# A change to a kernel

A Trainium2 kernel in raw Bass for eight cores. Each change is traced through the code before it is run; then its result is given, and at the end why.

## The inputs

From the reference program:

~~~python
kernel_name = 'mk_seq_preln_d1_jaxref_r4_5c32e5'
_drawn_inputs = setup_inputs
def setup_inputs(seed: int=0):
    np.random.seed(seed)
    _w = jnp.asarray
    def _L0_attn_setup():
        import jax, jax.numpy as jnp
        import numpy as np
        B, T, D, C = (4, 2048, 256, 64)
        key = jax.random.key(seed)
        k1, k2, k3 = jax.random.split(key, 3)
        out = jax.random.normal(k1, (B, T, D), jnp.float32)
        W_write = jax.random.normal(k2, (D, D), jnp.float32) / np.float32(np.sqrt(D))
        W_read = jax.random.normal(k3, (D, D), jnp.float32) / np.float32(np.sqrt(D))
        decay = jnp.float32(4.6)
        log_alpha = jnp.log(jnp.float32(0.03))
        return {'out': out, 'W_write': W_write, 'W_read': W_read, 'decay': decay, 'log_alpha': log_alpha}
    _L0_attn_in = _L0_attn_setup()
    def _L0_ffn_setup():
        import jax, jax.numpy as jnp
        import numpy as np
        HID = 256
        INTER = 1024
        RDIM = 128
        HEADS = 4
        NUM_EXPERTS = 4096
        NUM_KEYS = 128
        TOPK = 8
        B, T = (2, 512)
        key = jax.random.key(seed)
        ks = jax.random.split(key, 8)
        s = lambda fan_in: 1.0 / np.sqrt(fan_in)
        return {'hidden_states': jax.random.normal(ks[0], (B, T, HID), jnp.float32), 'Wq': jax.random.normal(ks[1], (HEADS * RDIM, HID), jnp.float32) * s(HID), 'keys': jax.random.normal(ks[2], (HEADS, NUM_KEYS, 2, RDIM // 2), jnp.float32) * s(RDIM // 2), 'down_embed': jax.random.normal(ks[3], (NUM_EXPERTS, HID), jnp.float32) * 0.02, 'up_embed': jax.random.normal(ks[4], (NUM_EXPERTS, HID), jnp.float32) * 0.02, 'Wg': jax.random.normal(ks[5], (INTER, HID), jnp.float32) * s(HID), 'Wu': jax.random.normal(ks[6], (INTER, HID), jnp.float32) * s(HID), 'Wd': jax.random.normal(ks[7], (HID, INTER), jnp.float32) * s(INTER)}
    _L0_ffn_in = _L0_ffn_setup()
    _d = {'L0_attn_out': _L0_attn_in['out'], 'L0_attn_W_write': _L0_attn_in['W_write'], 'L0_attn_W_read': _L0_attn_in['W_read'], 'L0_attn_decay': _L0_attn_in['decay'], 'L0_attn_log_alpha': _L0_attn_in['log_alpha'], 'L0_ffn_Wq': _L0_ffn_in['Wq'], 'L0_ffn_keys': _L0_ffn_in['keys'], 'L0_ffn_down_embed': _L0_ffn_in['down_embed'], 'L0_ffn_up_embed': _L0_ffn_in['up_embed'], 'L0_ffn_Wg': _L0_ffn_in['Wg'], 'L0_ffn_Wu': _L0_ffn_in['Wu'], 'L0_ffn_Wd': _L0_ffn_in['Wd']}
    _x0 = _d['L0_attn_out']
    _d['L0_attn_out'] = jax.random.normal(jax.random.fold_in(jax.random.key(seed), 1), (8, 512, 256), dtype=_x0.dtype)
    del _x0
    return _d
def setup_inputs(seed=0):
    import zlib
    import numpy as np
    out = dict(_drawn_inputs(seed))
    spreads = {}
    factors = {'L0_ffn_Wq': 8.0, 'L0_ffn_keys': 8.0, 'L0_ffn_down_embed': 8.0, 'L0_ffn_up_embed': 8.0}
    for name, (base, spread) in spreads.items():
        noise = np.random.default_rng([zlib.crc32(name.encode()), seed]).standard_normal(out[name].shape)
        drawn = base * np.exp(spread * noise) if base else spread * noise
        out[name] = jnp.asarray(drawn.astype(out[name].dtype))
    for name, factor in factors.items():
        out[name] = (out[name] * factor).astype(out[name].dtype)
    return out
~~~

## The kernel

This version passes the check below. Parts that the changes do not touch are left out, as marked.

~~~python
from contextlib import ExitStack
import concourse.bass as bass
from concourse import mybir
ALU = mybir.AluOpType
ACT = mybir.ActivationFunctionType
F32, F16, BF16, I32, U32 = mybir.dt.float32, mybir.dt.float16, mybir.dt.bfloat16, mybir.dt.int32, mybir.dt.uint32
AX_X = mybir.AxisListType.X
NCORES = 8
P = 128
T, D = 512, 256
NQ = T // P
KC = D // P
INTER = 1024
NIC = INTER // P
HEADS, NK, TOPK, HALF = 4, 128, 8, 64
PICKS = HEADS * TOPK
NE = 4096
NI = NE // P
EPS = 1e-5
X_SCALE = 2.0 ** 10
W_SCALE = 2.0 ** 14
P_SCALE = 2.0 ** 12
HALVES = ((0, 0), (0, 1), (1, 0))
EXPONENT = 0x7F800000
PIECE = 1024
NPIECE = 2 * KC * NE // PIECE
NDOWN = NPIECE // 2
BLOCKS = NI // NDOWN
NCHUNK = 4
CHUNK = P // NCHUNK
BUILD = CHUNK // 2
QUARTER = CHUNK // 4
NQUARTER = P // QUARTER
def dense_kernel(nc, x, wwrite, wreadT, scalars, wq, keys, down, up, wg, wu, wd,
                 ident_d, diffs_d, causal_d, iota_d, rank_d, umask_d, out):
    ctx = ExitStack()
    with ctx:
        def sbuf(name, cols, dt=F32):
            return ctx.enter_context(nc.sbuf_tensor(name, [P, cols], dt))
        sems = {}
        def sem(name):
            if name not in sems:
                sems[name] = ctx.enter_context(nc.semaphore(name))
            return sems[name]
        class Region:
            def __init__(self, whole, start=0):
                self.whole, self.at = whole, start
            def take(self, n, dt=F32):
                words = n if dt in (F32, I32, U32) else n // 2
                v = self.whole[:, self.at:self.at + words]
                self.at += words
                assert self.at <= self.whole.shape[1], self.at
                return v if dt == F32 else v.bitcast(dt)
# ... lines 54 to 56 left out
        def down_w(s, k, i):
            at = k * BLOCKS * P + (i % BLOCKS) * P
            return parts[:, i // BLOCKS, s, at:at + P]
        def up_w(s, i):
            at = (i % BLOCKS) * D
            return parts[:, NDOWN + i // BLOCKS, s, at:at + D]
# ... lines 63 to 67 left out
        att = [a.take(T - P * s) for s in range(NQ)]
        decay_tab = a.take(T)
        wc = a.take(KC * D).rearrange("p (k d) -> p k d", k=KC)
        x2n = a.take(NQ * D).rearrange("p (q d) -> p q d", q=NQ)
# ... lines 72 to 77 left out
        BLOCKS_RAW = s.at // T
        e = Region(zone, s.at)
        wq_sb = e.take(8 * D)[0:HALF].rearrange("p (g d) -> p g d", g=8)
        keys_sb = e.take(8 * NK)[0:HALF].rearrange("p (g k) -> p g k", g=8)
        ww_sb = e.take(KC * D).rearrange("p (k d) -> p k d", k=KC)
        wr_sb = e.take(KC * D).rearrange("p (k d) -> p k d", k=KC)
        diffs = e.take(T)
# ... lines 85 to 99 left out
        def a_rows(n, part, g):
            at = (part * BUILD + g) * NI
            return a_sb[:, n, :, at:at + NI]
# ... lines 103 to 106 left out
        xperm = s.take(NCHUNK * D).rearrange("p (c d) -> p c d", c=NCHUNK)
        P_LATE = s.at
        p_late = [s.take(NI // 2 * QUARTER * NQ).rearrange("p (i t) -> p i t", i=NI // 2) for _ in range(4)]
        NSCALED = 3
        VECTOR_SCALED = 8
        scaled_sb = sbuf("scaled", NSCALED * PIECE)
        scaled = scaled_sb[:, :].rearrange("p (n c) -> p n c", c=PIECE)
        squared = [scaled[:, n].bitcast(BF16) for n in (0, 1, 0, 2, 2, 2)]
        squared += [late[:, P_LATE + n * PIECE:P_LATE + (n + 1) * PIECE].bitcast(BF16) for n in (0, 1, 0)]
        small = sbuf("small", 6000)
        s = Region(small)
        x2s = s.take(2 * KC * T, F16).rearrange("p (s k t) -> p s k t", s=2, k=KC)
        x1 = s.take(NQ * D).rearrange("p (q d) -> p q d", q=NQ)
        p_late += [x1[:, 2 * n:2 * n + 2].rearrange("p q d -> p (q d)").rearrange("p (i t) -> p i t", i=NI // 2) for n in range(2)]
        top = s.take(2 * NQ * HEADS * TOPK).rearrange("p (g q h k) -> p g q h k", g=2, q=NQ, h=HEADS)
        topi = s.take(2 * NQ * HEADS * TOPK, U32).rearrange("p (g q h k) -> p g q h k", g=2, q=NQ, h=HEADS)
        comb = s.take(HEADS * 64).rearrange("p (h a b) -> p h a b", h=HEADS, a=TOPK)
        best = s.take(NQ * PICKS).rearrange("p (q h k) -> p q h k", q=NQ, h=HEADS)
        besti = s.take(NQ * PICKS, U32)
        rank_of = [s.take(NQ * PICKS, U32) for _ in range(2)]
        pick = [v.bitcast(F32) for v in rank_of]
        topf = s.take(2 * NQ * HEADS * TOPK).rearrange("p (g c r) -> p g c r", g=2, r=8)
        past = s.take(NQ * PICKS)
        esub = s.take(NQ * PICKS)
        esum = s.take(NQ * HEADS)
        table = s.take(3 * NQ * PICKS).rearrange("p (n c) -> p n c", n=3)
        tab16 = s.take(4 * P, F16).rearrange("p (n t) -> p n t", n=4)
        hit_i = s.take(BUILD * NI, F16).rearrange("p (g i) -> p g i", g=BUILD)
        hit_p = s.take(2 * BUILD * NI, F16).rearrange("p (s g i) -> p s g i", s=2, g=BUILD)
        stats = s.take(NQ * 6).rearrange("p (q n) -> p q n", q=NQ)
        mv = s.take(NQ * 2).rearrange("p (q n) -> p q n", q=NQ)
        half_var, std, r0, r1, step, shift = (s.take(NQ) for _ in range(6))
        ident = s.take(P)
        iota = s.take(P, F16)
        rank = s.take(TOPK)
        umask = s.take(NQ)
        scal = s.take(96)
        warm = s.take(P + 512, F16)
        psum = ctx.enter_context(nc.psum_tensor("psum", [P, 8 * 512], F32))
        def bank(n, count=1):
            return psum[:, 512 * n:512 * (n + count)]
        PAIR = (0, 4, 6, 2)
        SCORE_BANK = (4, 5, 0, 1)
        FOLD_BANK = (6, 7, 0, 1)
        WARM_UP = 11
        ACT_FROM, ACT_MASKS = 5, 2
        UP_BANK = (2, 3)
        DOWN_BANK = 6
        TABLE_BANK = 4
        def col(n, k=1):
            return scal[:, n:n + k]
        KF, WG, WU, WD_, DN0, DN, UP, WQ, KEY = range(9)
        mx, mxr, pw, rp, ws = (10 * n for n in range(5))
        SIM_OUT, GATE_IN, H_SCALE, MLP_OUT, Z_IN0, Z_IN, PROB, EXP_OUT = range(50, 58)
        DEC, LA, NEG, POS, NAB, EXPN, LNN, LOGG, ALPHA, EPSILON = range(60, 70)
        SQUARES = 72
        UNUSED = 80
        def weight_parts(m):
            return (kf_s[:, m].rearrange("p k n -> p (k n)"), wgu_s[:, m, 0].rearrange("p k n -> p (k n)"),
                    wgu_s[:, m, 1].rearrange("p k n -> p (k n)"), wd_s[:, m].rearrange("p c d -> p (c d)"))
        LOOK = NDOWN * PIECE // 4
        DOWN_AFTER, TABLES_AFTER = (3, 7), 7
        UP_PIECE_AFTER = (17, 18, 20, 22, 23, 25, 27, 29)
        SCATTER_AFTER = (9, 11, 19, 20, 23, 24, 28, 30)
        SCATTERS_AFTER_UP = (0, 0, 0, 2)
        EXP_AFTER = 3
        DOWN_PIECE_AFTER = (0, 2, 3, 7, 9, 11, 13)
        UP_SQUARES_AFTER = (7, 7, 9)
        KEEP_AFTER = (17, 18, 21, 22, 26, 27)
        EARLY = 6
        ITEMS = [(n // 4, n % 4, range(0, NI // 2)) for n in range(EARLY)]
        ITEMS += [(0, n, range(NI // 2 + h * NI // 4, NI // 2 + (h + 1) * NI // 4)) for h in range(2) for n in range(4)]
        ITEMS += [(1, n, range(0, NI)) for n in (2, 3)] + [(1, n, range(NI // 2, NI)) for n in (0, 1)]
        THIRD, LAST_CUT, WHOLE, ALL_WHOLE = EARLY, EARLY + 4, EARLY + 8, len(ITEMS)
        ITEMS += [(c, e, range(0, NI)) for c in range(2, NCHUNK) for e in range(4)]
        BUILD_AFTER = (ALL_WHOLE - 1, ALL_WHOLE + 1, ALL_WHOLE + 3)
        POOL_LOW = [WHOLE, WHOLE + 1, ALL_WHOLE - 1] + [k for k in range(ALL_WHOLE, len(ITEMS)) if k % 2]
        def g_part(part, k):
            c, e, blocks = ITEMS[k]
            return g_s[:, c % 2, part, blocks[0]:blocks[-1] + 1, e * QUARTER * NQ:(e + 1) * QUARTER * NQ]
        def g_full(k):
            n = len(ITEMS[k][2]) * QUARTER * NQ
            if n < PIECE:
                at = k % 4 * PIECE // 2
                return g32[:, at:at + n].rearrange("p (i t) -> p i t", t=QUARTER * NQ)
            place = k - WHOLE + 2 if k < ALL_WHOLE else (k - ALL_WHOLE) % 4
            whole = g32[:, place * PIECE:(place + 1) * PIECE] if place < 2 else scaled[:, place - 2]
            return whole.rearrange("p (i t) -> p i t", t=QUARTER * NQ)
        def before(k):
            return k - 1 if k == ALL_WHOLE else k - 4
        def g_low_done(engine, k):
            engine.wait_ge(sem("g_lo"), k + 1 - len([m for m in POOL_LOW if m <= k]))
            if k >= POOL_LOW[0]:
                engine.wait_ge(sem("g_lo_pool"), len([m for m in POOL_LOW if m <= k]))
        def g_ready(engine, c, first):
            k = {0: 3, NI // 2: THIRD + 3, 3 * NI // 4: LAST_CUT + 3}[first] if c == 0 else ALL_WHOLE + 4 * c - 5
            engine.wait_ge(sem("g_hi"), k + 1)
            g_low_done(engine, k)
        def g_low(engine, k):
            return engine.tensor_tensor(g_part(1, k), g_full(k), g_part(0, k), ALU.subtract)
        block = ctx.enter_context(nc.Block())
        @block.sync
        def _(sp):
            sp.dma_start(xin[:, 0:2], x.rearrange("(q t) d -> t q d", t=P)[:, 0:2]).then_inc(sem("x_in0"), 16)
            sp.dma_start(col(DEC, 2), scalars).then_inc(sem("scal_in"), 16)
            for dst, src in ((ident, ident_d), (ww_sb, wwrite.rearrange("(k p) d -> p k d", p=P)),
                             (wr_sb, wreadT.rearrange("(k p) d -> p k d", p=P))):
                sp.dma_start(dst, src).then_inc(sem("mat_in"), 16)
            sp.dma_start(diffs, diffs_d).then_inc(sem("diffs_in"), 16)
            sp.dma_start(wq_sb, wq.rearrange("(g n) d -> n g d", n=HALF)).then_inc(sem("wq_in"), 16)
            sp.dma_start(keys_sb, keys).then_inc(sem("key_in"), 16)
            sp.dma_start(causal, causal_d).then_inc(sem("causal_in"), 16)
            sp.dma_start(raw_gu[:, 0:KC * INTER], wg).then_inc(sem("gate_in"), 16)
            sp.dma_start(raw_gu[:, KC * INTER:], wu).then_inc(sem("up_in"), 16)
            sp.dma_start(raw_wd, wd).then_inc(sem("wd_in"), 16)
            for n in range(4):
                sp.dma_start(raw_emb[:, n * LOOK:(n + 1) * LOOK], down[:, n * LOOK:(n + 1) * LOOK]).then_inc(sem(f"dn_in{n}"), 16)
            for dst, src in ((iota, iota_d), (rank, rank_d), (umask, umask_d)):
                sp.dma_start(dst, src).then_inc(sem("const_in"), 16)
            sp.wait_ge(sem("x2_lo"), 2 * KC)
            for n in range(4):
                at = NDOWN * PIECE + n * LOOK
                sp.dma_start(raw_emb[:, at:at + LOOK], up[:, n * LOOK:(n + 1) * LOOK]).then_inc(sem(f"upw_in{n}"), 16)
            sp.wait_ge(sem("gu_full"), NIC)
            for c in range(NCHUNK):
                for q in range(NQ):
                    sp.dma_start(xperm[q:P:NQ, c], x1[c * CHUNK:(c + 1) * CHUNK, q]).then_inc(sem("perm_in"), 16)
            for c in range(NCHUNK):
                sp.wait_ge(sem("fin"), c + 1)
                sp.dma_start(out[c * P:(c + 1) * P], xperm[:, c]).then_inc(sem("stored"), 16)
            sp.wait_ge(sem("stored"), 16 * NCHUNK)
        @block.tensor
        def _(pe):
            def three(dst, stat, mov, ks=KC):
                n = 0
                for k in range(ks):
                    for s, m in HALVES:
                        last = pe.matmul(dst, stat(s, k), mov(m, k), start=(n == 0), stop=(n == 3 * ks - 1))
                        n += 1
                return last
            pe.wait_ge(sem("warm"), 1)
            for _ in range(WARM_UP):
                pe.matmul(bank(3), warm[:, 0:P], warm[:, P:], start=True, stop=True)
            def fold_attention(ec):
                pe.wait_ge(sem("mat_in"), 48)
                for k in range(KC):
                    last = pe.matmul(bank(2)[:, ec * D:(ec + 1) * D], ww_sb[:, k, ec * P:(ec + 1) * P], wr_sb[:, k, :],
                                     start=(k == 0), stop=(k == KC - 1))
                last.then_inc(sem("wc_full"), 1)
            def fold_keys(dc):
                for n in range(2):
                    for g in range(4):
                        last = pe.matmul(bank(FOLD_BANK[2 * dc + n])[:, g * NK:(g + 1) * NK],
                                         wq_sb[:, 4 * n + g, dc * P:(dc + 1) * P], keys_sb[:, 4 * n + g, :], start=True, stop=True)
                    last.then_inc(sem("kf_full"), 1)
            def transposed(dst, src, half, done):
                for q in (2 * half, 2 * half + 1):
                    for kc in range(KC):
                        at = (2 * kc + q % 2) * P
                        last = pe.transpose(dst[:, at:at + P], src[:, q, kc * P:(kc + 1) * P], ident)
                last.then_inc(sem(done), 1)
            fold_attention(0)
            pe.wait_ge(sem("xhat_first"), 1)
            transposed(bank(0), xhat, 0, "t1_full")
            pe.wait_ge(sem("xhat_second"), 1)
            transposed(bank(1), xhat, 1, "t1_full")
            fold_attention(1)
            pe.wait_ge(sem("xT"), 2)
            pe.wait_ge(sem("zero_col"), 1)
            for s in range(NQ):
                for k in range(KC):
                    last = pe.matmul(bank(SCORE_BANK[s])[:, 0:T - P * s], xT[:, k, s * P:(s + 1) * P], xT[:, k, 1 + s * P:1 + T],
                                     start=(k == 0), stop=(k == KC - 1))
                last.then_inc(sem("s_full"), 1)
            pe.wait_ge(sem("wc"), 1)
            for n in range(2):
                for q in (2 * n, 2 * n + 1):
                    for k in range(KC):
                        last = pe.matmul(bank(2 + n)[:, (q % 2) * D:(q % 2 + 1) * D], xT[:, k, 1 + q * P:1 + (q + 1) * P],
                                         wc[:, k, :], start=(k == 0), stop=(k == KC - 1))
                last.then_inc(sem("v_full"), 1)
            def reads(n):
                pe.wait_ge(sem("v_out"), n + 1)
                for q in (2 * n, 2 * n + 1):
                    pe.wait_ge(sem("att"), q + 1)
                    for s in range(q + 1):
                        last = pe.matmul(bank(4 + n)[:, (q % 2) * D:(q % 2 + 1) * D], att[s][:, (q - s) * P:(q - s + 1) * P],
                                         v_sb[:, s, :], start=(s == 0), stop=(s == q))
                last.then_inc(sem("r_full"), 1)
            def second_transpose(half):
                pe.wait_ge(sem("x2n_first"), half + 1)
                pe.wait_ge(sem("x2n_second"), half + 1)
                transposed(bank(2 + half), x2n, half, "t2_full")
            def similarities(q, n):
                pe.wait_ge(sem("x2_hi"), q // 2 + 1)
                for s, m in HALVES:
                    if (s, m) == (1, 0):
                        pe.wait_ge(sem("x2_lo"), KC * (q // 2 + 1))
                    for k in range(KC):
                        last = pe.matmul(bank(PAIR[q] + n), x2s[:, s, k].rearrange("p (t q) -> p q t", q=NQ)[:, q],
                                         kf_s[:, m, k, n * 512:(n + 1) * 512], start=((s, m, k) == (0, 0, 0)),
                                         stop=((s, m, k) == (1, 0, KC - 1)))
                last.then_inc(sem("sim_full"), 1)
            reads(0)
            pe.wait_ge(sem("wq_in"), 16)
            pe.wait_ge(sem("key_in"), 16)
            fold_keys(0)
            pe.wait_ge(sem("att"), NQ)
            fold_keys(1)
            reads(1)
            second_transpose(0)
            pe.wait_ge(sem("kf_lo"), 2 * KC)
            similarities(0, 0)
            pe.wait_ge(sem("x1"), 2)
            similarities(0, 1)
            similarities(1, 0)
            second_transpose(1)
            similarities(1, 1)
            for q in range(2, NQ):
                for n in range(2):
                    similarities(q, n)
            for c in range(NIC):
                if c < 4:
                    pe.wait_ge(sem("sim_out"), 2 * c + 2)
                else:
                    pe.wait_ge(sem("mlp_free"), c - 3)
                for g in range(2):
                    if c == 0:
                        pe.wait_ge(sem(("gate_lo", "up_lo")[g]), 1)
                    if c == NIC // 2:
                        pe.wait_ge(sem("up_lo"), 2)
                    last = three(bank(PAIR[c % 4] + g), lambda s, k: wgu_s[:, s, g, k, c * P:(c + 1) * P],
                                 lambda s, k: x2s[:, s, k])
                last.then_inc(sem("gu_full"), 1)
            def z(i):
                if i < 4:
                    pe.wait_ge(sem("mlp_free"), (5, 8)[i // 2])
                else:
                    pe.wait_ge(sem("z_out"), i - 3)
                pe.wait_ge(sem("emb_lo"), i // BLOCKS + 1)
                three(bank(i % 4), lambda s, k: down_w(s, k, i), lambda s, k: x2s[:, s, k]).then_inc(sem("z_full"), 1)
            def mlp_down(half):
                pe.wait_ge(sem("h_lo"), NIC)
                pe.wait_ge(sem("down_lo"), 1)
                for n in (2 * half, 2 * half + 1):
                    last = three(bank(DOWN_BANK + half)[:, (n % 2) * D:(n % 2 + 1) * D], lambda s, c: h_s[:, s, c, n * P:(n + 1) * P],
                                 lambda s, c: wd_s[:, s, c, :], ks=NIC)
                last.then_inc(sem("down_full"), 1)
            def tables():
                pe.wait_ge(sem("indices"), 1)
                pe.wait_ge(sem("probs"), 1)
                for m in range(3):
                    last = pe.transpose(bank(TABLE_BANK)[:, m * P:(m + 1) * P], table[:, m, :], ident)
                last.then_inc(sem("tab_full"), 1)
            def scatter(n):
                pe.wait_ge(sem("a_built"), n // 2 + 1)
                if n // 2 >= ACT_FROM:
                    pe.wait_ge(sem("a_masked"), n // 2 - ACT_FROM + 1)
                pe.wait_ge(sem("b_built"), n // 2 + 1)
                if n == 0:
                    pe.wait_ge(sem("tab_lo"), 1)
                elif n == 1:
                    pe.wait_ge(sem("x1_mlp"), 2)
                else:
                    pe.wait_ge(sem("p_used"), n - 1)
                    if n - 2 < EARLY:
                        pe.wait_ge(sem("p_late"), n - 1)
                for t in range(QUARTER):
                    g = (n % 2) * QUARTER + t
                    for part in range(2):
                        last = pe.matmul(bank(4 + 2 * (n % 2) + t // 4)[:, (t % 4) * P:(t % 4 + 1) * P],
                                         b_sb[:, n // 2 % 2, g, :], a_rows(n // 2 % 2, part, g),
# ... lines 379 to 412 left out
        def _(act):
            def copy(dst, src, scale=1.0):
                return act.activation(dst, src, ACT.Copy, scale=scale)
            def load_table(func, n):
                act.activation(col(UNUSED + n), col(EPSILON), func).then_inc(sem("table_loaded"), 1)
            def root_of_variance(norm, n):
                tiles = slice(0, NQ) if norm == "ln1" else slice(2 * n, 2 * n + 2)
                act.wait_ge(sem(norm + "_var"), n + 1)
                act.activation(std[:, tiles], mv[:, tiles, 1], ACT.Sqrt, bias=col(EPSILON)).then_inc(sem(norm + "_std"), 1)
            def normalised(norm, n, dst, src, tiles, done):
                act.wait_ge(sem(norm + "_scale"), n + 1)
                for q in tiles:
                    last = act.activation(dst[:, q], src[:, q], ACT.Identity, bias=shift[:, q:q + 1], scale=r1[:, q:q + 1])
                last.then_inc(sem(done), 1)
            act.dma_start(xin[:, 2:], x.rearrange("(q t) d -> t q d", t=P)[:, 2:]).then_inc(sem("x_in1"), 16)
# ... lines 428 to 438 left out
            act.wait_ge(sem("diffs_in"), 16)
            act.activation(decay_tab, diffs, ACT.Exp, scale=col(LOGG)).then_inc(sem("decay_exp"), 1)
            def squares(n, src, into):
                if n >= 2:
                    act.wait_ge(sem("squares"), n)
                act.activation(squared[n][0:src.shape[0]], src, ACT.Square, accum_out=into).then_inc(sem("squares"), 1)
            act.wait_ge(sem("wc_full"), 2)
            copy(wc.rearrange("p k d -> p (k d)"), bank(2), col(ALPHA)).then_inc(sem("wc"), 1)
# ... lines 447 to 455 left out
            def kf_hi(n):
                act.wait_ge(sem("kf_full"), n + 1)
                copy(kf_s[:, 0, n // 2, n % 2 * 512:(n % 2 + 1) * 512], bank(FOLD_BANK[n]), col(ws + KF)).then_inc(sem("kf_hi"), 1)
            def x2_hi(half):
                act.wait_ge(sem("t2_full"), half + 1)
                copy(x2s[:, 0].rearrange("p k (t q) -> p k q t", q=NQ)[:, :, 2 * half:2 * half + 2],
                     bank(2 + half).rearrange("p (k q t) -> p k q t", k=KC, q=2), X_SCALE).then_inc(sem("x2_hi"), 1)
            act.wait_ge(sem("wd_in"), 16)
            squares(1, raw_wd, col(mx + WD_))
            def table_squares(n):
                act.wait_ge(sem(f"dn_in{n}" if n < 4 else f"upw_in{n - 4}"), 16)
                squares(2 + n, raw_emb[:, n * LOOK:(n + 1) * LOOK], col(SQUARES + n) if n else col(mx + DN0))
# ... lines 468 to 484 left out
            def sim_out(q):
                for n in range(2):
                    act.wait_ge(sem("sim_full"), 2 * q + n + 1)
                    copy(sim[:, q, 4 * n:4 * n + 4].rearrange("p g k -> p (g k)"), bank(PAIR[q] + n),
                         col(SIM_OUT)).then_inc(sem("sim_out"), 1)
            def silu_gate(c):
                act.wait_ge(sem("gu_full"), c + 1)
                if c >= 2:
                    act.wait_ge(sem("mlp_free"), c - 1)
                act.activation(gate[:, c % 2], bank(PAIR[c % 4]), ACT.Silu, scale=col(GATE_IN)).then_inc(sem("gate"), 1)
            def h_hi(c):
                act.wait_ge(sem("mlp_free"), c + 1)
                copy(h_s[:, 0, c], h32[:, c % 3]).then_inc(sem("h_hi"), 1)
            def emb_hi(m):
                if m < VECTOR_SCALED:
                    act.wait_ge(sem("dn_scales"), 1 if m < 2 else 2)
                    if m >= NSCALED:
                        act.wait_ge(sem("emb_lo"), m - NSCALED + 1)
                    copy(scaled[:, m % NSCALED], raw_emb[:, m * PIECE:(m + 1) * PIECE], col(ws + (DN0 if m < 2 else DN))).then_inc(sem("dn_scaled"), 1)
                    act.wait_ge(sem("dn_scaled"), m + 1)
                else:
                    act.wait_ge(sem("scaled"), m - VECTOR_SCALED + 1)
                copy(parts[:, m, 0], scaled[:, m % NSCALED]).then_inc(sem("emb_hi"), 1)
            def silu_of(i):
                act.wait_ge(sem("z_full"), i + 1)
                act.activation(silu_z[:, i], bank(i % 4), ACT.Silu, scale=col(Z_IN0 if i < 2 * BLOCKS else Z_IN)).then_inc(sem("z_out"), 1)
            def keep_late(n):
                act.wait_ge(sem("p_used"), n + 1)
                if n == 4:
                    act.wait_ge(sem("perm_in"), 16 * NCHUNK * NQ)
                copy(p_late[n], bank(4 + 2 * (n % 2), 2).rearrange("p (t i) -> p i t", i=NI)[:, NI // 2:]).then_inc(sem("p_late"), 1)
            def g_hi(k):
                act.wait_ge(sem("g32"), k + 1)
                if k == 0:
                    act.wait_ge(sem("z_full"), NI // 2)
                if k == 4:
                    act.wait_ge(sem("z_full"), 3 * NI // 4)
                if k == WHOLE:
                    act.wait_ge(sem("z_full"), NI)
                if ITEMS[k][0] >= 2:
                    act.wait_ge(sem("up"), ITEMS[k][0] - 1)
                copy(g_part(0, k), g_full(k)).then_inc(sem("g_hi"), 1)
# ... lines 527 to 564 left out
                    if i == at:
                        keep_late(n)
                        g_hi(n)
            def mask_rows(n):
                act.wait_ge(sem("p_full"), 2 * (n - 2) + 2)
                act.wait_ge(sem("build_chain"), 3 * n + 3)
                for u in range(NQ - ACT_MASKS, NQ):
                    last = copy(a_sb[:, n % 2, u], hit_p.rearrange("p s g i -> p (s g i)"), umask[:, u:u + 1])
                last.then_inc(sem("a_masked"), 1)
            for k in range(EARLY, len(ITEMS)):
                g_hi(k)
                if k in BUILD_AFTER:
                    mask_rows(ACT_FROM + BUILD_AFTER.index(k))
        @block.vector
        def _(dve):
            def chained(name, between=()):
                count = [0]
                between = list(between)
                def link(ins):
                    count[0] += 1
                    ins.then_inc(sem(name), 1)
                    if between:
                        between.pop(0)()
                    dve.wait_ge(sem(name), count[0])
                return link
            def split(dst, src, scale, hi):
                return dve.scalar_tensor_tensor(dst, src, scale, hi, ALU.mult, ALU.subtract)
            def step_past():
                dve.sem_inc(sem("dve_steps"), 1)
            def moments(src, tiles):
                for q in tiles:
                    last = dve.bn_stats(stats[:, q], src[:, q])
                return last
            def norm_scale(norm, n, tiles, link, left):
                part = slice(tiles[0], tiles[-1] + 1)
                step_past()
                for q in left:
                    last = dve.bn_aggr(mv[:, q], stats[:, q])
                last.then_inc(sem(norm + "_var"), 1)
                dve.wait_ge(sem(norm + "_var"), n + 1)
                link(dve.tensor_scalar(half_var[:, part], mv[:, part, 1], EPS, -0.5, ALU.add, ALU.mult))
                dve.wait_ge(sem(norm + "_std"), n + 1)
                link(dve.reciprocal(r0[:, part], std[:, part]))
                link(dve.tensor_tensor(step[:, part], r0[:, part], r0[:, part], ALU.mult))
                link(dve.tensor_tensor(step[:, part], step[:, part], half_var[:, part], ALU.mult))
                link(dve.scalar_tensor_tensor(r1[:, part], step[:, part], 1.5, r0[:, part], ALU.add, ALU.mult))
                dve.scalar_tensor_tensor(shift[:, part], mv[:, part, 0], -1.0, r1[:, part], ALU.mult, ALU.mult).then_inc(sem(norm + "_scale"), 1)
            def normalise(dst, src, tiles, done):
                for q in tiles:
                    last = dve.tensor_scalar(dst[:, q], src[:, q], mv[:, q, 0:1], r1[:, q:q + 1], ALU.subtract, ALU.mult)
                last.then_inc(sem(done), 1)
            def largest(n, v, done):
                dve.tensor_reduce(col(n), v, AX_X, ALU.max, apply_absolute_value=True).then_inc(sem(done), 1)
            def scales(first, n, link):
                link(dve.tensor_scalar(col(mxr + first, n), col(mxr + first, n), 1e-30, None, ALU.max))
                link(dve.tensor_scalar(col(pw + first, n).bitcast(I32), col(mxr + first, n).bitcast(I32), EXPONENT, None, ALU.bitwise_and))
                link(dve.reciprocal(col(rp + first, n), col(pw + first, n)))
                link(dve.tensor_scalar(col(ws + first, n), col(rp + first, n), W_SCALE, None, ALU.mult))
            def root_scale_steps(first, n):
                return (
                    lambda: dve.tensor_scalar(col(mxr + first, n), col(mxr + first, n), 1e-36, None, ALU.max),
                    lambda: dve.tensor_scalar(col(pw + first, n).bitcast(I32), col(mxr + first, n).bitcast(I32), 1, EXPONENT,
                                              ALU.arith_shift_right, ALU.bitwise_and),
                    lambda: dve.tensor_scalar(col(pw + first, n), col(pw + first, n), 2.0 ** 64, None, ALU.mult),
                    lambda: dve.reciprocal(col(rp + first, n), col(pw + first, n)),
                    lambda: dve.tensor_scalar(col(ws + first, n), col(rp + first, n), W_SCALE, None, ALU.mult),
                )
            def root_scales(first, n, link):
                for run in root_scale_steps(first, n):
                    link(run())
            def log_gamma():
                dve.wait_ge(sem("ln_scal"), 1)
                dve.scalar_tensor_tensor(col(LOGG), col(POS), -1.0, col(LNN), ALU.mult, ALU.subtract).then_inc(sem("log_gamma"), 1)
            dve.memset(warm, 0.0).then_inc(sem("warm"), 1)
            dve.memset(xT[:, :, 0:1], 0.0).then_inc(sem("zero_col"), 1)
            dve.memset(col(EPSILON), EPS).then_inc(sem("epsilon"), 1)
            dve.memset(col(mx + WQ, 2), 0.0).then_inc(sem("max_zero"), 1)
            def aggregate(q):
                return dve.bn_aggr(mv[:, q], stats[:, q])
            for q in range(NQ):
                if q % 2 == 0:
                    dve.wait_ge(sem(f"x_in{q // 2}"), 16)
                moments(xin, (q,)).then_inc(sem("ln1_stats"), 1)
            for q in range(NQ - 1):
                dve.wait_ge(sem("ln1_stats"), q + 1)
                aggregate(q)
            dve.wait_ge(sem("ln1_stats"), NQ)
            norm_scale("ln1", 0, range(NQ), chained("ln1_chain"), (3,))
            normalise(xhat, xin, (0, 1), "xhat_first")
            dve.wait_ge(sem("scal_in"), 16)
            dve.tensor_scalar(col(NEG), col(DEC), -1.0, None, ALU.mult).then_inc(sem("scal_chain"), 1)
            dve.wait_ge(sem("scal_chain"), 1)
            dve.tensor_scalar(col(POS), col(NEG), 0.0, None, ALU.max).then_inc(sem("scal_chain"), 1)
            dve.tensor_tensor(col(NAB), col(NEG), col(DEC), ALU.min).then_inc(sem("scal_chain"), 1)
            for n in range(2):
                dve.wait_ge(sem("t1_full"), n + 1)
                dve.tensor_copy(xT[:, :, 1 + n * T // 2:1 + (n + 1) * T // 2],
                                bank(n).rearrange("p (k t) -> p k t", k=KC)).then_inc(sem("xT"), 1)
            def masked(s):
                dve.wait_ge(sem("s_full"), s + 1)
                dve.tensor_tensor(att[s], bank(SCORE_BANK[s])[:, 0:T - P * s], decay_tab[:, 0:T - P * s], ALU.mult).then_inc(sem("att"), 1)
            log_gamma()
            dve.wait_ge(sem("key_in"), 16)
            dve.wait_ge(sem("max_zero"), 1)
            dve.tensor_reduce(col(mx + KEY)[0:HALF], keys_sb.rearrange("p g k -> p (g k)"), AX_X, ALU.max, apply_absolute_value=True).then_inc(sem("key_max"), 1)
            dve.wait_ge(sem("gate_in"), 16)
            largest(mx + WG, raw_gu[:, 0:KC * INTER], "w_max")
            dve.wait_ge(sem("decay_tab"), 1)
            for s in range(2):
                masked(s)
            dve.wait_ge(sem("key_maxed"), 1)
            dve.tensor_scalar(col(mxr + WQ).bitcast(I32), col(mxr + WQ).bitcast(I32), 1, EXPONENT,
                              ALU.arith_shift_right, ALU.bitwise_and).then_inc(sem("kf_chain"), 1)
            dve.tensor_scalar(col(mxr + KEY).bitcast(I32), col(mxr + KEY).bitcast(I32), EXPONENT, None, ALU.bitwise_and).then_inc(sem("kf_chain"), 1)
            dve.wait_ge(sem("kf_chain"), 1)
            dve.tensor_scalar(col(pw + WQ), col(mxr + WQ), 2.0 ** 64, 2.0 ** -48, ALU.mult, ALU.max).then_inc(sem("kf_chain"), 1)
            dve.wait_ge(sem("kf_chain"), 2)
            dve.tensor_scalar(col(pw + KEY), col(mxr + KEY), 2.0 ** -48, 2.0 * HALF, ALU.max, ALU.mult).then_inc(sem("kf_chain"), 1)
            dve.wait_ge(sem("kf_chain"), 4)
            dve.tensor_tensor(col(pw + KF), col(pw + WQ), col(pw + KEY), ALU.mult).then_inc(sem("kf_chain"), 1)
            dve.wait_ge(sem("kf_chain"), 5)
            dve.reciprocal(col(rp + KF), col(pw + KF)).then_inc(sem("kf_chain"), 1)
            dve.tensor_scalar(col(SIM_OUT), col(pw + KF), 1.0 / (X_SCALE * W_SCALE), None, ALU.mult).then_inc(sem("sim_scale"), 1)
            dve.wait_ge(sem("kf_chain"), 6)
            dve.tensor_scalar(col(ws + KF), col(rp + KF), W_SCALE, None, ALU.mult).then_inc(sem("kf_scales"), 1)
            dve.wait_ge(sem("up_in"), 16)
            largest(mx + WU, raw_gu[:, KC * INTER:], "w_max")
            for s in range(2, NQ):
                masked(s)
            kf_hi, gate_hi, up_hi, down_hi = weight_parts(0)
            kf_lo, gate_lo, up_lo, down_lo = weight_parts(1)
            def kf_low(n):
                at = slice(n % 2 * 512, (n % 2 + 1) * 512)
                dve.wait_ge(sem("kf_hi"), n + 1)
                split(kf_s[:, 1, n // 2, at], bank(FOLD_BANK[n]), col(ws + KF), kf_s[:, 0, n // 2, at]).then_inc(sem("kf_lo"), 1)
            def x2_low(half):
                dve.wait_ge(sem("x2_hi"), half + 1)
                for k in range(KC):
                    hi, lo = (x2s[:, m, k].rearrange("p (t q) -> p q t", q=NQ)[:, 2 * half:2 * half + 2] for m in range(2))
                    split(lo, bank(2 + half)[:, 2 * k * P:2 * (k + 1) * P].rearrange("p (q t) -> p q t", q=2), X_SCALE,
                          hi).then_inc(sem("x2_lo"), 1)
            def down_step(n):
                def run():
                    if n:
                        dve.wait_ge(sem("wd_chain"), n)
                    down_steps[n]().then_inc(sem("wd_chain"), 1)
                return run
            down_steps = root_scale_steps(WD_, 2)
            dve.wait_ge(sem("xsum"), 1)
            def after_attention(n):
                dve.wait_ge(sem("r_full"), n + 1)
                dve.tensor_tensor(x1[:, 2 * n:2 * n + 2].rearrange("p q d -> p (q d)"), bank(4 + n),
                                  xin[:, 2 * n:2 * n + 2].rearrange("p q d -> p (q d)"), ALU.add).then_inc(sem("x1"), 1)
                dve.wait_ge(sem("x1"), n + 1)
            def second_norm(n):
                link = chained(f"ln2_chain{n}")
                link(moments(x1, (2 * n, 2 * n + 1)))
                norm_scale("ln2", n, (2 * n, 2 * n + 1), link, (2 * n, 2 * n + 1))
                normalise(x2n, x1, (2 * n,), "x2n_first")
            after_attention(0)
            second_norm(0)
            for m in (0, 2, 1, 3):
                kf_low(m)
            after_attention(1)
            x2_low(0)
            second_norm(1)
            link = chained("w_chain", [down_step(m) for m in range(len(down_steps))])
            dve.wait_ge(sem("w_maxed"), 1)
            scales(WG, 2, link)
            link(dve.tensor_scalar(col(GATE_IN), col(pw + WG), 1.0 / (X_SCALE * W_SCALE), None, ALU.mult))
            link(dve.tensor_scalar(col(H_SCALE), col(rp + WG), 1.0 / (8 * X_SCALE * W_SCALE), None, ALU.mult))
            dve.wait_ge(sem("wd_chain"), len(down_steps))
            link(dve.tensor_scalar(col(Z_IN0), col(pw + DN0), 1.0 / (X_SCALE * W_SCALE), None, ALU.mult))
            dve.sem_inc(sem("w_scales"), 1)
            dve.sem_inc(sem("dn_scales"), 1)
            x2_low(1)
            raw_up = raw_gu[:, KC * INTER:]
            dve.tensor_scalar(raw_up, raw_up, col(ws + WU), None, ALU.mult).then_inc(sem("up_scaled"), 1)
            dve.tensor_scalar(raw_wd, raw_wd, col(ws + WD_), None, ALU.mult).then_inc(sem("down_scaled"), 1)
            def top8_halves(q):
                dve.wait_ge(sem("sim_out"), 2 * q + 2)
                if q:
                    dve.wait_ge(sem("topped"), q)
                step_past()
                for g in range(8):
                    last = dve.max(top[:, g // 4, q, g % 4], sim[:, q, g])
                last.then_inc(sem("top_chain"), 1)
                dve.wait_ge(sem("top_chain"), 4 * q + 1)
                dve.tensor_tensor(comb, top[:, 0, q, :, :].unsqueeze(3).to_broadcast([P, HEADS, 8, 8]),
                                  top[:, 1, q, :, :].unsqueeze(2).to_broadcast([P, HEADS, 8, 8]), ALU.add).then_inc(sem("top_chain"), 1)
            def top8_pairs(q):
                dve.wait_ge(sem("top_chain"), 4 * q + 1)
                step_past()
                for g in range(8):
                    last = dve.max_index(topi[:, g // 4, q, g % 4], top[:, g // 4, q, g % 4], sim[:, q, g])
                last.then_inc(sem("top_chain"), 1)
                dve.wait_ge(sem("top_chain"), 4 * q + 2)
                step_past()
                for h in range(HEADS):
                    last = dve.max(best[:, q, h], comb[:, h].rearrange("p a b -> p (a b)"))
                last.then_inc(sem("top_chain"), 1)
                dve.wait_ge(sem("top_chain"), 4 * q + 4)
                step_past()
                for h in range(HEADS):
                    last = dve.max_index(besti[:, (q * HEADS + h) * 8:(q * HEADS + h) * 8 + 8], best[:, q, h],
                                         comb[:, h].rearrange("p a b -> p (a b)"))
                last.then_inc(sem("topped"), 1)
            def hidden(c):
                dve.wait_ge(sem("gate"), c + 1)
                if c >= 3:
                    dve.wait_ge(sem("h_lo"), c - 2)
                dve.scalar_tensor_tensor(h32[:, c % 3], bank(PAIR[c % 4] + 1), col(H_SCALE), gate[:, c % 2],
                                         ALU.mult, ALU.mult).then_inc(sem("mlp_free"), 1)
            def ranks():
                dve.wait_ge(sem("topped"), NQ)
                dve.tensor_scalar(rank_of[0], besti, 3, None, ALU.logical_shift_right)
                dve.tensor_scalar(rank_of[1], besti, 7, None, ALU.bitwise_and).then_inc(sem("ranks"), 1)
                dve.wait_ge(sem("ranks"), 1)
                dve.wait_ge(sem("const_in"), 48)
                for g in range(2):
                    dve.tensor_tensor(hit[g], rank_of[g].rearrange("p (g k) -> p g k", k=8).unsqueeze(3).to_broadcast([P, NQ * HEADS, 8, 8]),
                                      rank.unsqueeze(1).unsqueeze(1).to_broadcast([P, NQ * HEADS, 8, 8]),
                                      ALU.is_equal).then_inc(sem("hit"), 1)
                dve.tensor_copy(topf, topi.rearrange("p g q h r -> p g (q h) r")).then_inc(sem("hit"), 1)
                bq = best.rearrange("p q h k -> p (q h) k")
                dve.tensor_tensor(esub.rearrange("p (g k) -> p g k", k=8), bq, bq[:, :, 0:1].to_broadcast([P, NQ * HEADS, 8]),
                                  ALU.subtract).then_inc(sem("esub"), 1)
            def select():
                dve.wait_ge(sem("hit"), 3)
                dve.tensor_tensor(hit_key[0], hit[0], topf[:, 0].unsqueeze(2).to_broadcast([P, NQ * HEADS, 8, 8]), ALU.mult).then_inc(sem("first_keys"), 1)
                dve.wait_ge(sem("first_keys"), 1)
                dve.tensor_reduce(pick[0].rearrange("p (g k) -> p g k", k=8), hit_key[0], AX_X, ALU.add).then_inc(sem("picks"), 1)
                dve.wait_ge(sem("second_keys"), 1)
                dve.tensor_reduce(pick[1].rearrange("p (g k) -> p g k", k=8), hit_key[1], AX_X, ALU.add).then_inc(sem("picks"), 1)
            def indices():
                dve.wait_ge(sem("picks"), 2)
                dve.tensor_scalar(past, pick[0], float(NI), float(P - 1), ALU.is_ge, ALU.mult).then_inc(sem("past"), 1)
                dve.tensor_scalar(table[:, 0], pick[0], float(NI - 1), None, ALU.min)
                dve.wait_ge(sem("past"), 1)
                dve.tensor_tensor(table[:, 1], pick[1], past, ALU.max).then_inc(sem("indices"), 1)
            def softmax():
                link = chained("softmax_chain")
                dve.wait_ge(sem("exped"), 1)
                e3 = esub.rearrange("p (g k) -> p g k", k=8)
                link(dve.tensor_reduce(esum, e3, AX_X, ALU.add))
                link(dve.reciprocal(esum, esum))
                dve.tensor_tensor(table[:, 2, :].rearrange("p (g k) -> p g k", k=8), e3,
                                  esum.unsqueeze(2).to_broadcast([P, NQ * HEADS, 8]), ALU.mult).then_inc(sem("probs"), 1)
            def add_mlp(half):
                dve.wait_ge(sem("down_full"), half + 1)
                dve.wait_ge(sem("perm_in"), 16 * NCHUNK * NQ)
                for n in (2 * half, 2 * half + 1):
                    last = dve.scalar_tensor_tensor(xperm[:, n], bank(DOWN_BANK + half)[:, (n % 2) * D:(n % 2 + 1) * D], col(MLP_OUT),
                                                    xperm[:, n], ALU.mult, ALU.add)
                last.then_inc(sem("x1_mlp"), 1)
# ... lines 820 to 869 left out
            def g_lo(k):
                if k not in POOL_LOW:
                    dve.wait_ge(sem("g_hi"), k + 1)
                    g_low(dve, k).then_inc(sem("g_lo"), 1)
            def emb_scaled(m):
                dve.wait_ge(sem("emb_lo"), m - NSCALED + 1)
                dve.tensor_scalar(scaled[:, m % NSCALED], raw_emb[:, m * PIECE:(m + 1) * PIECE], col(ws + UP), None,
                                  ALU.mult).then_inc(sem("scaled"), 1)
            def finish(c):
                dve.wait_ge(sem("up"), c + 1)
                if c == 0:
                    dve.wait_ge(sem("x1_mlp"), 2)
                dve.scalar_tensor_tensor(xperm[:, c], bank(UP_BANK[c % 2])[:, 0:D], col(EXP_OUT), xperm[:, c],
                                         ALU.mult, ALU.add).then_inc(sem("fin"), 1)
# ... lines 884 to 981 left out
        def _(pool):
            MAX = bass.bass_isa.ReduceOp.max
# ... lines 984 to 987 left out
            pool.wait_ge(sem("decay_exp"), 1)
            pool.tensor_tensor(decay_tab, decay_tab, causal, ALU.mult).then_inc(sem("decay_tab"), 1)
            pool.wait_ge(sem("squares"), 1)
            pool.wait_ge(sem("key_max"), 1)
# ... lines 992 to 1004 left out
            def emb_lo(m):
                pool.wait_ge(sem("emb_hi"), m + 1)
                pool.tensor_tensor(parts[:, m, 1], scaled[:, m % NSCALED], parts[:, m, 0], ALU.subtract).then_inc(sem("emb_lo"), 1)
            def h_lo(c):
                pool.wait_ge(sem("h_hi"), c + 1)
                pool.tensor_tensor(h_s[:, 1, c], h32[:, c % 3], h_s[:, 0, c], ALU.subtract).then_inc(sem("h_lo"), 1)
            def select():
                pool.wait_ge(sem("hit"), 3)
                pool.tensor_tensor(hit_key[1], hit[1], topf[:, 1].unsqueeze(2).to_broadcast([P, NQ * HEADS, 8, 8]), ALU.mult).then_inc(sem("second_keys"), 1)
            def differ(n):
                if n == 0:
                    pool.wait_ge(sem("tab_ij"), 1)
                if n >= 2:
                    pool.wait_ge(sem("p_full"), 2 * (n - 2) + 2)
                pool.tensor_tensor(b_sb[:, n % 2], iota.unsqueeze(1).to_broadcast([P, BUILD, P]),
                                   tab16[:, 1, BUILD * n:BUILD * (n + 1)].unsqueeze(2).to_broadcast([P, BUILD, P]),
                                   ALU.subtract).then_inc(sem("b_differ"), 1)
# ... lines 1022 to 1054 left out
def kernel(L0_attn_out, L0_attn_W_write, L0_attn_W_read, L0_attn_decay, L0_attn_log_alpha, L0_ffn_Wq,
# ... lines 1056 to 1060 left out
    def rows128(w):
        w = np.asarray(w)
        return np.ascontiguousarray(w.reshape(-1, 128, w.shape[1]).transpose(1, 0, 2).reshape(128, -1))
    def one(v):
        return np.ascontiguousarray(np.broadcast_to(np.asarray(v).reshape(1, 1), (128, 1)))
    down = np.asarray(L0_ffn_down_embed).reshape(NDOWN, BLOCKS * P, KC, P).transpose(3, 0, 2, 1).reshape(P, -1)
    lane, tok = np.arange(128)[:, None], np.arange(T)[None, :]
    shared = [
        ("wwrite", np.ascontiguousarray(L0_attn_W_write)),
        ("wreadT", np.ascontiguousarray(np.asarray(L0_attn_W_read).T)),
        ("scalars", np.concatenate([one(L0_attn_decay), one(L0_attn_log_alpha)], axis=1)),
# ... lines 1072 to 1077 left out
        ("wd", rows128(np.asarray(L0_ffn_Wd).T)),
        ("ident", np.eye(128, dtype=np.float32)),
        ("diffs", np.maximum(tok - 1 - lane, 0).astype(np.float32)),
        ("causal", (tok > lane).astype(np.float32)),
# ... lines 1082 to 1087 left out
    arrays, args = {}, [nc.dram_tensor("in_x", [T, D], F32, kind="ExternalInput").ap()]
    for name, arr in shared:
        arrays[f"in_{name}"] = arr
        args.append(nc.dram_tensor(f"in_{name}", arr.shape, mb.dt.from_np(arr.dtype), kind="ExternalInput").ap())
    args.append(nc.dram_tensor("out_0", [T, D], F32, kind="ExternalOutput").ap())
# ... lines 1093 to 1098 left out
~~~

## The check

Each version is built for the chip and then run in the instruction-level simulator with its race detector on. The run must end, and the outputs must be finite and agree with the reference within bounds. A version can fail by a data race, a semaphore race, a deadlock, NaN or inf, wrong values, a read of memory that it has not written, or a refusal by the build. The simulator fills memory that was never written with NaN and refuses most reads of bytes that still belong to an earlier tile. The race detector takes semaphore waits and drains, with what follows from them, as order. Queue order serves between TensorE's matmuls and transposes, except in the row-tile case below; on another engine it does not order a compute instruction's write after an earlier compute instruction's read, whatever the distance. It also counts as data races, when nothing orders them, two engines on one PSUM bank and 32-partition quadrant, reads included; two matmuls from different row tiles of one tiling mode into one bank and quadrant; and two Pool instructions in which different Q7 cores both read or both write the same 16 partitions, the cores being counted from each operand's start partition. A wait on an engine's compute instruction covers its earlier compute instructions. Most reads of SBUF or PSUM bytes last written under another tensor's name are refused, padding included.

## Change 1, to the kernel above

~~~diff
--- before.py
+++ after.py
@@ -209,7 +209,8 @@
         def _(sp):
             sp.dma_start(xin[:, 0:2], x.rearrange("(q t) d -> t q d", t=P)[:, 0:2]).then_inc(sem("x_in0"), 16)
             sp.dma_start(col(DEC, 2), scalars).then_inc(sem("scal_in"), 16)
-            for dst, src in ((ident, ident_d), (ww_sb, wwrite.rearrange("(k p) d -> p k d", p=P)),
+            sp.dma_start(ident, ident_d).then_inc(sem("ident_in"), 16)
+            for dst, src in ((ww_sb, wwrite.rearrange("(k p) d -> p k d", p=P)),
                              (wr_sb, wreadT.rearrange("(k p) d -> p k d", p=P))):
                 sp.dma_start(dst, src).then_inc(sem("mat_in"), 16)
             sp.dma_start(diffs, diffs_d).then_inc(sem("diffs_in"), 16)
@@ -248,7 +249,7 @@
             for _ in range(WARM_UP):
                 pe.matmul(bank(3), warm[:, 0:P], warm[:, P:], start=True, stop=True)
             def fold_attention(ec):
-                pe.wait_ge(sem("mat_in"), 48)
+                pe.wait_ge(sem("mat_in"), 32)
                 for k in range(KC):
                     last = pe.matmul(bank(2)[:, ec * D:(ec + 1) * D], ww_sb[:, k, ec * P:(ec + 1) * P], wr_sb[:, k, :],
                                      start=(k == 0), stop=(k == KC - 1))
@@ -265,11 +266,12 @@
                         at = (2 * kc + q % 2) * P
                         last = pe.transpose(dst[:, at:at + P], src[:, q, kc * P:(kc + 1) * P], ident)
                 last.then_inc(sem(done), 1)
-            fold_attention(0)
+            pe.wait_ge(sem("ident_in"), 16)
             pe.wait_ge(sem("xhat_first"), 1)
             transposed(bank(0), xhat, 0, "t1_full")
             pe.wait_ge(sem("xhat_second"), 1)
             transposed(bank(1), xhat, 1, "t1_full")
+            fold_attention(0)
             fold_attention(1)
             pe.wait_ge(sem("xT"), 2)
             pe.wait_ge(sem("zero_col"), 1)
@@ -667,11 +669,11 @@
             dve.wait_ge(sem("key_in"), 16)
             dve.wait_ge(sem("max_zero"), 1)
             dve.tensor_reduce(col(mx + KEY)[0:HALF], keys_sb.rearrange("p g k -> p (g k)"), AX_X, ALU.max, apply_absolute_value=True).then_inc(sem("key_max"), 1)
+            dve.wait_ge(sem("decay_tab"), 1)
+            for s in range(NQ):
+                masked(s)
             dve.wait_ge(sem("gate_in"), 16)
             largest(mx + WG, raw_gu[:, 0:KC * INTER], "w_max")
-            dve.wait_ge(sem("decay_tab"), 1)
-            for s in range(2):
-                masked(s)
             dve.wait_ge(sem("key_maxed"), 1)
             dve.tensor_scalar(col(mxr + WQ).bitcast(I32), col(mxr + WQ).bitcast(I32), 1, EXPONENT,
                               ALU.arith_shift_right, ALU.bitwise_and).then_inc(sem("kf_chain"), 1)
@@ -689,8 +691,6 @@
             dve.tensor_scalar(col(ws + KF), col(rp + KF), W_SCALE, None, ALU.mult).then_inc(sem("kf_scales"), 1)
             dve.wait_ge(sem("up_in"), 16)
             largest(mx + WU, raw_gu[:, KC * INTER:], "w_max")
-            for s in range(2, NQ):
-                masked(s)
             kf_hi, gate_hi, up_hi, down_hi = weight_parts(0)
             kf_lo, gate_lo, up_lo, down_lo = weight_parts(1)
             def kf_low(n):
~~~

### Trace

1. The hunks in order.
 - SP: the `ident` load moves from `mat_in` to a new semaphore `ident_in`; `mat_in` now gets two increments of 16, 32 in all.
 - PE: `fold_attention` waits `mat_in` at 32 instead of 48.
 - PE: a wait on `ident_in` at 16 is added before the first transposes; `fold_attention(0)` moves behind both `transposed` calls. Banks 0, 1, 2.
 - DVE: the `decay_tab` wait and all four `masked(s)` move ahead of `gate_in` and `largest(mx + WG, ...)`; the later `masked` loop for s = 2, 3 goes. Banks 4, 5, 0, 1; semaphores `s_full`, `att`, `w_max`.

2. Who else waits on `mat_in` or uses `ident`? Printed waits on `mat_in` stand only in `fold_attention`. Both DMAs share it, and 32 is their full total, so 32 can only mean both landed. A wait at 48 in an unseen part would hang; lines 428 to 438 and 447 to 455 of the scalar block and 984 to 987 of the Pool block are left out, and nothing printed suggests one. Users of `ident`: `transposed` and `tables`, both on PE behind `ident_in` at 16. Closed by `pe.wait_ge(sem("ident_in"), 16)`.

3. PE order. Bank 3 takes warm-up matmuls, banks 0 and 1 transposes, bank 2 the two folds. `fold_attention(0)` writes columns 0 to 255, `fold_attention(1)` columns 256 to 511. Each group opens with `start` on the same bank; the first is finished before the second starts, so clearing written-bits damages no open sum. Each increments `wc_full`; the scalar engine waits at 2 before copying bank 2. Previously two increments also. Does any printed waiter want `wc_full` at 1? None.

4. Does a cycle form through PE? `fold_attention(0)` now waits behind `xhat_first` and `xhat_second`. `xhat_first` comes from DVE after `norm_scale`, which needs `ln1_std` from the scalar engine. The scalar engine waits on `wc_full` at 2 only later, after `decay_exp`. `xhat_second` is produced in the omitted scalar lines or the like; `fold_attention(1)` already stood behind it and `wc_full` at 2 already depended on it. So `wc` gains no new dependency.

5. DVE: `masked(s)` waits `s_full` at s + 1. The PE score matmuls need `xT` at 2, `zero_col`, then write banks 4, 5, 0, 1. Do scores 2 and 3 need anything that DVE produces after the new place? Score 2 writes bank 0, read earlier by `tensor_copy` into `xT`, ordered by `xT` at 2. All four run before `pe.wait_ge(sem("wc"), 1)`. So `s_full` reaches 4 without later DVE work.

6. `decay_tab` comes from Pool after `decay_exp` and `causal`; the scalar `decay_exp` needs `LOGG`, from `log_gamma()`, which remains ahead. Pool issues `decay_tab` before `squares` and `key_max` waits; its earlier lines 984 to 987 are unseen, but DVE waited on `decay_tab` before. Could those lines wait for `w_max` at 1? Before the change `largest(mx + WG)` preceded the `decay_tab` wait, now it follows. The printed order places the multiplication ahead of `squares` 1 and `key_max`, and four lines most plausibly carry the preamble; the wait on `w_max` is not printed.

7. The scalar engine up to `s_full`: `squares(0, ...)` sits in omitted lines. Pool then waits `squares` 1 and `key_max`, giving `key_maxed`. DVE increments `key_max` before the masks, so this chain stays intact. Does anything upstream of `s_full` need `w_max`? PE printed waits there are `xhat_*`, `xT`, `zero_col`, `mat_in`: no.

8. Downstream banks. FOLD_BANK is (6, 7, 0, 1). `fold_keys(0)` writes 6 and 7; `fold_keys(1)` writes 0 and 1 after `att` at NQ, now met sooner. `v` goes to banks 2 and 3; bank 2 after `wc`. `reads(0)` writes bank 4, whose reader `masked(0)` is covered by its `att` at 1 and 2 waits; `reads(1)` writes bank 5, behind `att` 4. `att` now comes sooner, but each of these `att` waits still covers the masks that read the bank, so nothing loses a guard there.

9. Does the moved work lose a wait that implied order? `att[s]` lives in region a, and `masked(2)`, `masked(3)` formerly followed `gate_in`, `key_maxed`, `up_in`. Region a also holds `decay_tab`, `wc`, `x2n`; whether `att[2]` overlays loaded data such as `raw_gu`, `wq_sb` or `keys_sb` turns on omitted lines 54 to 56, 63 to 67 and 72 to 77. `keys_sb` and `wq_sb` are in `zone` after `s.at`, and are still read by PE after `att` 4, so they cannot share with `att`. `att[0]` and `att[1]` were already written before `key_maxed`; `att[2]` and `att[3]` adjoin them in `a.take`. No earlier tenant of that region is printed.

10. `kf_chain`, `w_max` counts: `largest` calls keep their order, WG then WU, so a count of 1 still means WG. `key_maxed` and `sim_scale` are just later. `xsum` is waited on after `largest(WU)`; the removed masks leave no chained semaphore. The writes of `att` are consumed on PE by `att` values 1 to 4, in order.

11. Same-engine DVE hazards: the masks write only `att`, read PSUM and `decay_tab`; the neighbouring reductions write `col`. No overlap of bytes.

12. The riskiest access is the early writes of `att[2]` and `att[3]`, and score reads from banks 0 and 1; `dve.wait_ge(sem("s_full"), s + 1)` closes the latter. The remaining risk sits in unseen waits. The forecast is a pass.

Verdict before the run: it passes the check (chance of passing: 83 in 100).

### Result

The version passed the check. It also gave the right result on a Trainium2 chip.

## Why change 1 passed

A near version failed with a semaphore race:

~~~text
SemaphoreRace: PE (I-117) waits for semaphore $102 mat_in >= 16, which can be met by SP (I-54) (incremented it to 16) and also by SP (I-56) (incremented it to 48): on hardware the wait may pass after either.
~~~

From that version to this one:

~~~diff
--- before.py
+++ after.py
@@ -210,5 +210,6 @@
             sp.dma_start(xin[:, 0:2], x.rearrange("(q t) d -> t q d", t=P)[:, 0:2]).then_inc(sem("x_in0"), 16)
             sp.dma_start(col(DEC, 2), scalars).then_inc(sem("scal_in"), 16)
-            for dst, src in ((ident, ident_d), (ww_sb, wwrite.rearrange("(k p) d -> p k d", p=P)),
+            sp.dma_start(ident, ident_d).then_inc(sem("ident_in"), 16)
+            for dst, src in ((ww_sb, wwrite.rearrange("(k p) d -> p k d", p=P)),
                              (wr_sb, wreadT.rearrange("(k p) d -> p k d", p=P))):
                 sp.dma_start(dst, src).then_inc(sem("mat_in"), 16)
@@ -249,5 +250,5 @@
                 pe.matmul(bank(3), warm[:, 0:P], warm[:, P:], start=True, stop=True)
             def fold_attention(ec):
-                pe.wait_ge(sem("mat_in"), 48)
+                pe.wait_ge(sem("mat_in"), 32)
                 for k in range(KC):
                     last = pe.matmul(bank(2)[:, ec * D:(ec + 1) * D], ww_sb[:, k, ec * P:(ec + 1) * P], wr_sb[:, k, :],
@@ -266,5 +267,5 @@
                         last = pe.transpose(dst[:, at:at + P], src[:, q, kc * P:(kc + 1) * P], ident)
                 last.then_inc(sem(done), 1)
-            pe.wait_ge(sem("mat_in"), 16)
+            pe.wait_ge(sem("ident_in"), 16)
             pe.wait_ge(sem("xhat_first"), 1)
             transposed(bank(0), xhat, 0, "t1_full")
~~~

The riskiest place is the wait that lets PE start its transposes as soon as `ident` has landed. Three loads used to share `mat_in`, and `fold_attention` waited for 48, the sum of all three, which only all three landing can give.

The near version kept that sharing and put `pe.wait_ge(sem("mat_in"), 16)` before `transposed(bank(0), xhat, 0, "t1_full")`. The message names the pair: I-54 brought `mat_in` to 16 and I-56 brought it to 48, and the wait may pass after either. The Trainium skill's DMA page gives the ground: two DMAs in flight on one semaphore can fill a partial count between them, so 16 does not say that `ident` is in SBUF.

Here `sp.dma_start(ident, ident_d).then_inc(sem("ident_in"), 16)` is the only printed increment of `ident_in`, so `pe.wait_ge(sem("ident_in"), 16)` means that this load is complete. `mat_in` keeps two loads, and 32 is again their full sum.

The moved masks keep their guards: each `masked(s)` waits `s_full` at s + 1, all four follow `decay_tab`, and the score matmuls that raise `s_full` come before PE's wait on `wc`, so they need no DVE work placed after the masks.

The trace in hindsight. The forecast was right. Step 2 decided it: it found both users of `ident` behind `ident_in` at 16, and 32 to be the whole of `mat_in`. It closed on full totals but did not say that a partial count on a shared semaphore was the danger avoided. Step 8's "`reads(1)` writes bank 5, behind `att` 4" holds in the code: `reads(1)` waits `att` at 3 and 4, and `pe.wait_ge(sem("att"), NQ)` precedes it.

Step 7's list of PE's printed waits leaves out `warm` and the new `ident_in`; neither needs `w_max`, so its answer stands. Step 4 on the producer of `xhat_second`, step 6 on Pool's earlier lines and step 9 on what shares region a rested on left-out lines, step 6 with a guess. The pass shows no hang or race there in the simulator, and the chip gave the right result.

To carry over. When a change lets an engine start after one of several DMAs that share a semaphore, check that every wait on it asks for the full sum of the DMAs in flight; a wait for one alone needs that DMA on its own semaphore, or the other increments ordered after the wait or after that DMA's increment.
